# A change to a kernel

A Trainium2 kernel in Tile for eight cores. Each change is traced through the code before it is run; then its result is given, and at the end why.

## The inputs

From the reference program:

~~~python
kernel_name = 'mk_xattn_ffn_d2_seqx_r8_ab98fc'
~~~

The reference program's inputs, by name, type and shape, before any split over the cores:

~~~text
x: bfloat16 [16, 56, 128]
ctx_1024: bfloat16 [16, 1500, 128]
L0_xattn_Wq: bfloat16 [128, 128]
L0_xattn_bq: bfloat16 [128]
L0_xattn_Wk: bfloat16 [128, 128]
L0_xattn_bk: bfloat16 [128]
L0_xattn_Wv: bfloat16 [128, 128]
L0_xattn_bv: bfloat16 [128]
L0_xattn_Wo: bfloat16 [128, 128]
L0_ffn_w_gate: bfloat16 [384, 128]
L0_ffn_w_up: bfloat16 [384, 128]
L0_ffn_w_down: bfloat16 [128, 384]
L1_xattn_Wq: bfloat16 [128, 128]
L1_xattn_Wk: bfloat16 [128, 128]
L1_xattn_Wv: bfloat16 [128, 128]
L1_xattn_gru_wih: bfloat16 [384, 128]
L1_xattn_gru_whh: bfloat16 [384, 128]
L1_xattn_gru_bih: bfloat16 [384]
L1_xattn_gru_bhh: bfloat16 [384]
L1_xattn_slot_norm_w: bfloat16 [128]
L1_xattn_input_norm_w: bfloat16 [128]
L1_ffn_Wg: bfloat16 [8, 128, 512]
L1_ffn_Wu: bfloat16 [8, 128, 512]
L1_ffn_Wd: bfloat16 [8, 512, 128]
~~~

## The kernel

This version passes the check below. Parts that the changes do not touch are left out, as marked.

~~~python
import concourse.bass as bass
import concourse.bass_isa as bass_isa
import concourse.tile as tile
from concourse import mybir
F32 = mybir.dt.float32
BF = mybir.dt.bfloat16
I16 = mybir.dt.int16
U16 = mybir.dt.uint16
I32 = mybir.dt.int32
AX = mybir.AxisListType
OP = mybir.AluOpType
AF = mybir.ActivationFunctionType
ET = mybir.EngineType
GROUPS = [list(range(8))]
B, N, M, D = 2, 56, 1500, 128
NT = B * N
CP, CC = 125, 12
QMAX = 32767.0
S0 = 8 ** -0.5
S1 = 128 ** -0.5
LARGE = 1e28
BOOST = (1.0, 0.0)
QB = 10.0
WARM = 5
FILL = (0.07, 0.15, 8.0)
PEC = (3, 6, 9, 11)
MAGIC, NA, NB = 0x5F376908, 1.5008789, 1.5000006
EPS_HI = 9.98377799987793e-07
EPS_LO = 1e-6 - EPS_HI
ALL8 = ("core_a", "core_b", "hbm")
class Sched:
    LAT = {("V", "V"): 0.13, ("P", "P"): 0.0, ("A", "A"): 0.17, ("G", "G"): 0.1}
    LAT1 = {("V", "V"): 0.18, ("P", "P"): 0.0, ("A", "A"): 0.17, ("G", "G"): 0.1, ("V", "P"): 0.15, ("A", "P"): 0.17, ("A", "V"): 0.15,
            ("V", "A"): 0.14, ("G", "V"): 0.09, ("V", "G"): 0.18}
    def __init__(self, lats=None):
        self.lats = lats or self.LAT
        self.ops, self.wr, self.rd, self.base = [], {}, {}, 0.0
    def op(self, eng, dur, fn, r=(), w=(), t0=0.0, boost=0.0):
        i = len(self.ops)
        deps = set()
        for k in r:
            deps.update(self.wr.get(k, ()))
        for k in w:
            deps.update(self.wr.get(k, ()))
            deps.update(self.rd.get(k, ()))
        for k in w:
            self.wr[k], self.rd[k] = [i], []
        for k in r:
            self.rd.setdefault(k, []).append(i)
        deps.discard(i)
        self.ops.append(dict(e=eng, d=dur, f=fn, deps=deps, t0=t0, boost=boost + self.base))
    def lat(self, a, b):
        return self.lats.get((a["e"], b["e"]), 0.2)
    def run(self, fill=None):
        n = len(self.ops)
        succ = [[] for _ in range(n)]
# ... lines 57 to 66 left out
        for i in avail:
            ready[i] = self.ops[i]["t0"]
        order = []
        while avail:
            best = None
            for i in avail:
                o = self.ops[i]
                st = max(ready[i], free.get(o["e"], 0.0))
                if best is None or st < best:
                    best = st
            engs = {self.ops[i]["e"] for i in avail if max(ready[i], free.get(self.ops[i]["e"], 0.0)) <= best + 1e-9}
# ... lines 78 to 90 left out
            for j in succ[i]:
                left[j] -= 1
                ready[j] = max(ready.get(j, self.ops[j]["t0"]), end + self.lat(o, self.ops[j]))
                if left[j] == 0:
                    avail.append(j)
        order.sort(key=lambda q: (self.ops[q]["st"], q))
        done, out = set(), []
        def put(q):
            if q in done:
                return
            done.add(q)
            for d in sorted(self.ops[q]["deps"]):
                put(d)
            out.append(q)
# ... lines 105 to 107 left out
        for q in out:
            o = self.ops[q]
            if fill is not None and o["e"] == "P":
                at = max(at, fill[3])
                while o["st"] - at > fill[2]:
# ... lines 113 to 118 left out
def dv(n, mode=1.0):
    return 0.062 + n / 960.0 / mode
def ap_(n):
    return 0.051 + n / 1200.0
def as_(n):
    return 0.093 + n / 1200.0
def gp(n):
    return 0.1 + n / 550.0
def mm(n, k=1):
    return 0.06 + k * max(0.05, n / 1400.0)
def input_shard_spec():
    return {
        "x": (ALL8, None, None),
        "ctx_1024": (ALL8, None, None),
        "L0_ffn_w_gate": (ALL8, None),
        "L0_ffn_w_up": (ALL8, None),
        "L0_ffn_w_down": (ALL8, None),
    }
def kernel(tc, ins, outs):
    nc = tc.nc
    vec, act, pool_e, pe, sp = nc.vector, nc.scalar, nc.gpsimd, nc.tensor, nc.sync
    ins = {k: v[tuple(slice(None) for _ in v.shape)] for k, v in ins.items()}
    out = outs[0][:, :, :]
    with tc.sbuf_pool(name="const", bufs=1) as cst:
        act.preload_act_table(AF.Exp)
        x_sb = cst.tile([NT, D], BF, name="x_sb")
        ctx = cst.tile([CP, B, CC, D], BF, name="ctx")
        wsm = cst.tile([128, 7, 128], BF, name="wsm")
        rows = cst.tile([4, 128], BF, name="rows")
# ... lines 148 to 156 left out
        lw = cst.tile([48, 3, 128], BF, name="lw")
# ... lines 158 to 164 left out
        wgru = cst.tile([128, 6, 128], BF, name="wgru")
        sp.dma_start(out=wgru[:, 0:3], in_=ins["L1_xattn_gru_wih"].rearrange("(c p) h -> p c h", p=128))
        sp.dma_start(out=wgru[:, 3:6], in_=ins["L1_xattn_gru_whh"].rearrange("(c p) h -> p c h", p=128))
        brow = cst.tile([6, 128], BF, name="brow")
        sp.dma_start(out=brow[0:3, :], in_=ins["L1_xattn_gru_bih"].rearrange("(c p) -> c p", p=128))
        sp.dma_start(out=brow[3:6, :], in_=ins["L1_xattn_gru_bhh"].rearrange("(c p) -> c p", p=128))
        mg = cst.tile([128, 8, 512], BF, name="mg")
        mu = cst.tile([128, 8, 512], BF, name="mu")
        md = cst.tile([128, 8, 4, 128], BF, name="md")
# ... lines 174 to 178 left out
        def T(shape, dt, name):
            return cst.tile(shape, dt, name=name)
        idb, idf = T([128, 128], BF, "idb"), T([128, 128], F32, "idf")
        m16, hmask = T([128, 16], F32, "m16"), T([128, 8], F32, "hmask")
        mx, warm = T([128, 1], F32, "mx"), T([128, 1], F32, "warm")
        V4L = CC * 128
        v4 = [T([128, 4 * V4L + 32], BF, f"v4_{b}") for b in range(B)]
        onesm, ones = T([128, 160], BF, "onesm"), T([128, 128], BF, "ones")
        ctxT = [T([128, CC, 128], BF, f"ctxT{b}") for b in range(B)]
        kT = T([128, B, CC, 128], BF, "kT")
        cols, wT = T([128, 4], F32, "cols"), T([128, 4, 128], BF, "wT")
        qbd = T([128, B, 8, N], BF, "qbd")
        oT = T([128, NT], BF, "oT")
# ... lines 192 to 200 left out
        def rsqrt(S, v, p, k, r, w, boost=0.0):
            uid[0] += 1
            n = f"rq{uid[0]}"
            ti, y, hw, t = T([p, k], I32, n + "i"), T([p, k], F32, n + "y"), T([p, k], F32, n + "w"), T([p, k], F32, n + "t")
            S.op("V", 0.07, lambda: vec.tensor_scalar(out=ti[:], in0=v.bitcast(I32), scalar1=1, scalar2=None,
                                                      op0=OP.logical_shift_right), r=[r], w=[n + "i"], boost=boost)
            S.op("V", 0.07, lambda: vec.tensor_scalar(out=hw[:], in0=v, scalar1=-0.5, scalar2=None, op0=OP.mult),
                 r=[r], w=[n + "w"], boost=boost)
            S.op("V", 0.07, lambda: vec.tensor_scalar(out=y[:].bitcast(I32), in0=ti[:], scalar1=-1.0, scalar2=float(MAGIC),
                                                      op0=OP.mult, op1=OP.add), r=[n + "i"], w=[n + "y"], boost=boost)
            for j, c in enumerate((NA, NB)):
                if k == 1:
                    S.op("V", 0.07, lambda: vec.scalar_tensor_tensor(out=t[:], in0=y[:], scalar=hw[:, 0:1], in1=y[:],
                                                                     op0=OP.mult, op1=OP.mult),
                         r=[n + "y", n + "w"], w=[n + "t"], boost=boost)
                else:
                    S.op("V", 0.07, lambda: vec.tensor_tensor(out=t[:], in0=y[:], in1=hw[:], op=OP.mult),
                         r=[n + "y", n + "w"], w=[n + "t"], boost=boost)
                    S.op("V", 0.07, lambda: vec.tensor_tensor(out=t[:], in0=t[:], in1=y[:], op=OP.mult),
                         r=[n + "y"], w=[n + "t"], boost=boost)
                S.op("V", 0.07, lambda c=c: vec.scalar_tensor_tensor(out=y[:], in0=t[:], scalar=c, in1=y[:], op0=OP.add,
                                                                     op1=OP.mult),
                     r=[n + "t"], w=[n + "y"] + ([w] if j else []), boost=boost)
            return y
        def center(S, src, dst, r, w, wr, name, both=False):
            k = 2 if both else 1
            st, mv, ve = T([NT, 6], F32, name + "_st"), T([NT, 2], F32, name + "_mv"), T([NT, k], F32, name + "_ve")
            S.op("V", 0.2, lambda: vec.bn_stats(out=st[:], in_=src[:]), r=[r], w=[f"{name}st"])
            S.op("V", 0.075, lambda: vec.bn_aggr(out=mv[:], in_=st[:]), r=[f"{name}st"], w=[f"{name}mv"])
            S.op("V", 0.07, lambda: vec.tensor_scalar(out=ve[:, 0:1], in0=mv[:, 1:2], scalar1=1e-5, scalar2=None, op0=OP.add),
                 r=[f"{name}mv"], w=[name + "vea"])
            if both:
                S.op("V", 0.07, lambda: vec.tensor_scalar(out=ve[:, 1:2], in0=mv[:, 1:2], scalar1=1.0 + 1e-6, scalar2=1e-11,
                                                          op0=OP.mult, op1=OP.add), r=[f"{name}mv"], w=[name + "veb"])
            S.op("V", 0.0, None, r=[name + "vea", name + "veb"], w=[name + "ve"])
            y = rsqrt(S, ve[:], NT, k, name + "ve", wr)
            S.op("V", 0.2, lambda: vec.tensor_scalar(out=dst[:], in0=src[:], scalar1=mv[:, 0:1], scalar2=None,
                                                     op0=OP.subtract), r=[r, f"{name}mv"], w=[w])
            return y
        def cp(eng, out_, in_):
            (act.copy if eng == "A" else vec.tensor_copy)(out_, in_)
        def vmul(out_, in0, s1, s2=None, op0=OP.mult, op1=None):
            if op1 is None:
                vec.tensor_scalar(out=out_, in0=in0, scalar1=s1, scalar2=s2, op0=op0)
            else:
                vec.tensor_scalar(out=out_, in0=in0, scalar1=s1, scalar2=s2, op0=op0, op1=op1)
        with tc.psum_pool(name="psA", bufs=1) as psA:
            SC = [psA.tile([128, 2, 512], F32, name=f"sc{i}", bufs=1) for i in range(3)]
            TR = psA.tile([128, 512], F32, name="tr", bufs=1)
            o_ps = psA.tile([128, 512], F32, name="o", bufs=1)
            S = Sched(Sched.LAT1)
            for k, t0 in (("x", 2.0), ("ctx00", 2.9), ("Wq", 3.2), ("Wk", 3.3), ("ctx01", 5.3), ("Wv", 5.3), ("bq", 4.6),
                          ("ctx1", 5.4), ("lw", 6.2), ("rows", 7.4), ("Wo", 8.0), ("L1w", 8.5), ("gru", 9.0), ("brow", 10.0)):
                S.op("D", 0.0, None, w=[k], t0=t0)
            def mk_id():
                pool_e.memset(idb[:], 1.0)
                pool_e.affine_select(out=idb[:], in_=idb[:], pattern=[[-1, 128]], compare_op=OP.is_equal, fill=0.0,
                                     base=0, channel_multiplier=1)
            S.op("G", 0.4, mk_id, w=["idb"], t0=1.95, boost=50)
            def mk_m16():
                pool_e.memset(m16[:], 1.0)
                pool_e.affine_select(out=m16[:], in_=m16[:], pattern=[[-8, 16]], compare_op=OP.is_ge, fill=0.0,
                                     base=0, channel_multiplier=1)
                pool_e.affine_select(out=m16[:], in_=m16[:], pattern=[[8, 16]], compare_op=OP.is_ge, fill=0.0,
                                     base=7, channel_multiplier=-1)
                pool_e.tensor_tensor(out=hmask[:], in0=m16[:, 0:8], in1=m16[:, 8:16], op=OP.add)
                pool_e.memset(mx[:], 0.0)
                pool_e.tensor_copy(out=idf[:], in_=idb[:])
            S.op("G", 0.9, mk_m16, r=["idb"], w=["m16", "idf", "mx"], boost=40)
            def mk_ones():
                vec.memset(onesm[:], 0.0)
                vec.memset(onesm[:].rearrange("p (j x) -> p j x", x=40)[:, :, 0:8], 1.0)
                vec.memset(ones[:], 1.0)
                vec.memset(dcol[:], 1.0 / D)
                for b in range(B):
                    vec.memset(ctxT[b][:, :, 125:128], 0.0)
                    vec.memset(pnT[b][:, :, 125:128], 0.0)
            S.op("V", 0.4, mk_ones, w=["ones"], boost=50)
            def v4z(eng, b, g):
                eng.memset(v4[b][:, 0:4 * V4L].bitcast(F32).rearrange("p (j x) -> p j x", j=4)[:, :, 256 * g:256 * g + 256], 0.0)
            for g in range(3):
                S.op("G", 0.9, lambda g=g: v4z(pool_e, 0, g), r=["idf"] + ([f"v40{g - 1}m"] if g else []), w=[f"v40{g}m"], boost=30)
            S.op("G", 2.7, lambda: pool_e.memset(v4[1][:].bitcast(F32), 0.0), r=["v402m"], w=["v410m", "v411m", "v412m"])
            def tpose(dst, src, np_, nf, ps, pk, r, w, eng, boost=0.0):
                tv = ps.bitcast(BF)[0:nf, 0:np_]
                S.op("P", mm(np_, 1), lambda: pe.transpose(out=tv, in_=src, identity=idb[0:np_, 0:np_]), r=r + ["idb"], w=[pk],
                     boost=boost)
                S.op(eng, ap_(np_), lambda: cp(eng, dst, tv), r=[pk], w=w, boost=boost)
            def ctx_t(b, lo, n, ps, pk, eng, r, boost=0.0):
                tv = ps.bitcast(BF).rearrange("p (c m) -> p c m", m=128)
                def f():
                    for c in range(n):
                        pe.transpose(out=tv[:, c, 0:CP], in_=ctx[:, b, lo + c, :], identity=idb[0:CP, 0:CP])
                S.op("P", 0.02 + 0.105 * n, f, r=[r, "idb"], w=[pk], boost=boost)
                S.op(eng, 0.093 + 0.104 * n if eng == "A" else 0.08 + 0.065 * n,
                     lambda: cp(eng, ctxT[b][:, lo:lo + n, 0:CP], tv[:, 0:n, 0:CP]), r=[pk, "ones"],
                     w=[f"cT{b}{g}" for g in range(lo // 4, (lo + n) // 4)], boost=boost)
            def k_proj(b, g, ps, pk, eng):
                S.op("P", mm(512), lambda: pe.matmul(ps, lhsT=wT[:, 1, :], rhs=ctxT[b][:, 4 * g:4 * g + 4, :], start=True, stop=True),
                     r=["WkT", f"cT{b}{g}"], w=[pk])
                S.op(eng, 0.48 if eng == "A" else 0.6, lambda: cp(eng, kT[:, b, 4 * g:4 * g + 4, :].rearrange("p c m -> p (c m)"), ps),
                     r=[pk], w=[f"k{b}{g}"])
            def v_proj(b, g, ps, pk, eng):
                dg = v4[b][:].rearrange("p (j x) -> p j x", x=V4L + 8)[:, :, 0:V4L].rearrange("p j (c q) -> p j c q", q=32)
                def f():
                    for c in range(4):
                        pe.matmul(ps[0:CP, 128 * c:128 * c + 128], lhsT=ctxT[b][:, 4 * g + c, 0:CP], rhs=wT[:, 2, :],
                                  start=True, stop=True)
                S.op("P", mm(128, 4), f, r=["WvT", f"cT{b}{g}"], w=[pk])
                S.op(eng, 0.6, lambda: cp(eng, dg[0:CP, :, 16 * g:16 * g + 16, 0:8],
                                          ps[0:CP, :].rearrange("p (c j d) -> p j c d", j=4, d=8)),
                     r=[pk, f"v4{b}{g}m"], w=[f"v{b}{g}"])
            xc, xcT, y0, dg0 = T([NT, D], BF, "xc"), T([128, NT], BF, "xcT"), T([NT, D], BF, "y0"), T([NT, NT], BF, "dg0")
            S.base = QB
            ctx_t(0, 0, 4, SC[0][:, 0], "sc0", "V", "ctx00", 2)
            rs0 = center(S, x_sb, xc, "x", "xc", "rs0", "ln0")
            tpose(wT[:, 0, :], wsm[:, 0, :], 128, 128, SC[1][:, 0], "sc1", ["Wq"], ["WqT"], "A", boost=6)
            tv0 = o_ps[:].bitcast(BF)
            S.op("P", mm(112), lambda: pe.transpose(out=tv0[:, 0:NT], in_=xc[:], identity=idb[0:NT, 0:NT]), r=["xc", "idb"], w=["o"], boost=6)
            S.op("A", ap_(112), lambda: act.copy(xcT[:], tv0[:, 0:NT]), r=["o"], w=["xcT"], boost=6)
            S.op("P", mm(128), lambda: pe.matmul(o_ps[0:NT, 0:128], lhsT=xcT[:], rhs=wT[:, 0, :], start=True, stop=True),
                 r=["xcT", "WqT"], w=["o"], boost=6)
            S.op("A", ap_(128), lambda: act.copy(y0[:], o_ps[0:NT, 0:128]), r=["o"], w=["y0"], boost=6)
            S.op("V", 0.1, lambda: vmul(dg0[:], idb[0:NT, 0:NT], rs0[:, 0:1]), r=["rs0", "idb"], w=["dg0"], boost=6)
            S.op("P", mm(112), lambda: pe.matmul(o_ps[:, 0:NT], lhsT=y0[:], rhs=dg0[:], start=True, stop=True), r=["y0", "dg0"], w=["o"],
                 boost=6)
            S.op("P", 0.05, lambda: pe.transpose(out=SC[0][:, 1].bitcast(BF)[:, 0:1], in_=rows[0:1, :],
                                                 identity=idb[0:1, 0:1]), r=["bq", "idb"], w=["sc0"])
            S.op("V", 0.06, lambda: vec.tensor_copy(out=cols[:, 0:1], in_=SC[0][:, 1].bitcast(BF)[:, 0:1]),
                 r=["sc0"], w=["cols0"])
            def mk_q(b):
                vec.scalar_tensor_tensor(
                    out=qbd[:, b], in0=o_ps[:, b * N:(b + 1) * N].unsqueeze(1).to_broadcast([128, 8, N]),
                    scalar=cols[:, 0:1], in1=hmask[:].unsqueeze(2).to_broadcast([128, 8, N]), op0=OP.add, op1=OP.mult)
            S.op("V", 0.6, lambda: mk_q(0), r=["o", "cols0", "m16"], w=["qbd0"], boost=6)
            S.op("V", 0.6, lambda: mk_q(1), r=["o", "cols0", "m16"], w=["qbd1"], boost=-QB)
            tpose(wT[:, 1, :], wsm[:, 1, :], 128, 128, TR[:], "tr", ["Wk"], ["WkT"], "A", boost=2)
            k_proj(0, 0, SC[1][:, 0], "sc1", "A")
            S.base = 0.0
            ctx_t(0, 4, 8, SC[2][:, 0], "sc2", "V", "ctx01")
            tpose(wT[:, 2, :], wsm[:, 2, :], 128, 128, TR[:], "tr", ["Wv"], ["WvT"], "V")
            S.base = 4.0
            v_proj(0, 0, TR[:], "tr", "V")
            k_proj(0, 1, TR[:], "tr", "V")
            k_proj(0, 2, TR[:], "tr", "V")
            v_proj(0, 1, TR[:], "tr", "V")
            v_proj(0, 2, TR[:], "tr", "V")
            ctx_t(1, 0, 8, TR[:], "tr", "V", "ctx1")
            k_proj(1, 0, TR[:], "tr", "V")
            ctx_t(1, 8, 4, TR[:], "tr", "V", "ctx1")
            k_proj(1, 1, TR[:], "tr", "V")
            v_proj(1, 0, TR[:], "tr", "V")
            k_proj(1, 2, TR[:], "tr", "V")
            v_proj(1, 1, TR[:], "tr", "V")
            v_proj(1, 2, TR[:], "tr", "V")
            S.base = 0.0
            NP = 12
            P_ = [T([CP, 2, 2, 4, N], BF, f"p{i}") for i in range(NP)]
            dsum = [T([CP, 2, 2, 4, N], BF, f"dsum{b}") for b in range(B)]
            rc = T([128, B, N], F32, "rc")
            def col_tiles(lhs, src, lo, start, stop):
                for j in range(4):
                    for g in range(4):
                        pe.matmul(o_ps[32 * g:32 * g + 32, lo:lo + N], lhsT=lhs(j, g), rhs=src[:, g // 2, g % 2, j, :],
                                  start=(start and j == 0), stop=(stop and j == 3),
                                  tile_position=(0, 32 * g), skip_group_check=True)
            one = lambda j, g: onesm[0:CP, 32 * j:32 * j + 32]
            def attend_chunk(i):
                b, c = i // CC, i % CC
                s, p, sk = SC[i % 3], P_[i % NP], [f"sc{i % 3}"]
                pk = f"p{i % NP}"
                def sc_():
                    for r in range(2):
                        rw = slice(64 * r, 64 * r + 64)
                        pe.matmul(s[:, r, 0:448], lhsT=kT[rw, b, c, :], rhs=qbd[rw, b].rearrange("p h n -> p (h n)"),
                                  start=True, stop=True)
                S.op("P", 0.4, sc_, boost=0.5 * (2 * CC - i), r=[f"k{b}{c // 4}", f"qbd{b}"], w=sk)
                S.op("A", 0.8, lambda: act.activation(out=p[:].rearrange("p r g j n -> p r (g j n)"), in_=s[0:CP, :, 0:448],
                                                      func=AF.Exp, scale=S0), r=sk, w=[pk])
                ok = "o"
                S.op("P", 0.25, lambda: col_tiles(
                    lambda j, g: v4[b][0:CP, j * V4L + c * 128 + 32 * g:j * V4L + c * 128 + 32 * g + 32], p, 0, c == 0, c == CC - 1),
                    r=[pk, f"v{b}{c // 4}"], w=[ok])
                fl = "p r g j n -> p (r g j n)"
                if c in PEC:
                    S.op("P", 0.25, lambda: col_tiles(one, p, N, False, c == CC - 1), r=[pk, "ones"] + [f"ds{b}"] * (c == CC - 1), w=[ok])
                elif c >= 1:
                    a_, ak = (P_[(i - 1) % NP], f"p{(i - 1) % NP}") if c == 1 else (dsum[b], f"ds{b}")
                    S.op("V", 0.53, lambda: vec.tensor_tensor(out=dsum[b][:].rearrange(fl), in0=a_[:].rearrange(fl),
                                                              in1=p[:].rearrange(fl), op=OP.add), r=[pk, ak], w=[f"ds{b}"])
                if c == CC - 2:
                    S.op("P", 0.25, lambda: col_tiles(one, dsum[b], N, False, False), r=[f"ds{b}", "ones"], w=[ok])
                if c == CC - 1:
                    S.op("V", 0.42, lambda: vec.reciprocal(out=rc[:, b], in_=o_ps[:, N:2 * N]), r=[ok], w=[f"rc{b}"])
                    S.op("V", 0.13, lambda: vec.tensor_tensor(out=oT[:, b * N:(b + 1) * N], in0=o_ps[:, 0:N], in1=rc[:, b],
                                                              op=OP.mult), r=[ok, f"rc{b}"], w=[f"oT{b}"])
            for i in range(CC):
                attend_chunk(i)
            for i in range(CC, 2 * CC):
                attend_chunk(i)
            for b in range(B):
                S.op("A", 1.4, lambda b=b: act.activation(out=csq[:, b], in_=ctxT[b][:], func=AF.Square), r=[f"p{k}" for k in range(NP)], w=[f"csq{b}"])
            nb = 12
            wv = lw[:].rearrange("p c (k i) -> p (c k) i", i=32)
            am, q0, r_, s_, inv, sh, sl = (T([48, nb], F32, "lq_" + n_) for n_ in ("am", "q0", "r", "s", "inv", "sh", "sl"))
            bc = lambda a_: a_[:].unsqueeze(2).to_broadcast([48, nb, 32])
            lq1, lt1, le1 = T([48, nb, 32], BF, "lq_q1"), T([48, nb, 32], F32, "lq_t1"), T([48, nb, 32], F32, "lq_e1")
            lqi, ldq = T([48, nb, 32], I16, "lq_qi"), T([48, 3, 128], BF, "lq_dq")
            wl = T([128, 3, 48], BF, "wl")
            S.op("V", 0.47, lambda: vec.tensor_reduce(out=am[:], in_=wv, axis=AX.X, op=OP.max, apply_absolute_value=True),
                 r=["lw"], w=["am"], t0=13.0)
            S.op("V", 0.07, lambda: vmul(q0[:], am[:], 1.0 / 7.0), r=["am"], w=["q0"])
            S.op("V", 0.07, lambda: vec.scalar_tensor_tensor(out=r_[:], in0=q0[:], scalar=-8.0, in1=am[:], op0=OP.mult, op1=OP.add),
                 r=["q0", "am"], w=["r_"])
            S.op("V", 0.07, lambda: vec.tensor_tensor(out=r_[:], in0=r_[:], in1=q0[:], op=OP.add), r=["q0"], w=["r_"])
            S.op("V", 0.07, lambda: vec.scalar_tensor_tensor(out=s_[:], in0=r_[:], scalar=1.0 / 7.0, in1=q0[:], op0=OP.mult, op1=OP.add),
                 r=["r_", "q0"], w=["s_"])
            S.op("V", 0.07, lambda: vmul(s_[:], s_[:], 1e-12, op0=OP.max), w=["s_"])
            S.op("V", 0.16, lambda: vec.reciprocal(out=inv[:], in_=s_[:]), r=["s_"], w=["inv"])
            S.op("V", 0.07, lambda: vec.tensor_scalar(out=sh[:].bitcast(I32), in0=s_[:].bitcast(I32), scalar1=-256, scalar2=None,
                                                      op0=OP.bitwise_and), r=["s_"], w=["sh"])
            S.op("V", 0.07, lambda: vec.tensor_tensor(out=sl[:], in0=s_[:], in1=sh[:], op=OP.subtract), r=["sh"], w=["sl"])
            pt = pool_e.tensor_tensor
            def f():
                pt(out=lq1[:], in0=wv, in1=bc(inv), op=OP.mult)
                pt(out=lt1[:], in0=lq1[:], in1=bc(sh), op=OP.mult)
                pt(out=le1[:], in0=wv, in1=lt1[:], op=OP.subtract)
                pt(out=lt1[:], in0=lq1[:], in1=bc(sl), op=OP.mult)
                pt(out=le1[:], in0=le1[:], in1=lt1[:], op=OP.subtract)
                pt(out=le1[:], in0=le1[:], in1=bc(inv), op=OP.mult)
                pt(out=lqi[:], in0=lq1[:], in1=le1[:], op=OP.add)
            S.op("G", 5.6, f, r=["inv", "sl", "sh", "lw"], w=["lqi"])
            S.op("V", 0.2, lambda: vmul(lqi[:], lqi[:], 7.0, -8.0, OP.min, OP.max), w=["lqi"])
            S.op("V", 0.47, lambda: vec.tensor_tensor(out=ldq[:].rearrange("p c (k i) -> p (c k) i", i=32), in0=lqi[:], in1=bc(s_),
                                                      op=OP.mult), r=["lqi", "s_"], w=["ldq"])
            tb = TR[:].bitcast(BF)
            def f():
                for i in range(3):
                    pe.transpose(out=tb[:, i * 48:(i + 1) * 48], in_=ldq[:, i, :], identity=idb[0:48, 0:48])
                pe.transpose(out=tb[:, 160:288], in_=wsm[:, 3, :], identity=idb[:])
                pe.transpose(out=tb[:, 144:148], in_=rows[:], identity=idb[0:4, 0:4])
                pe.transpose(out=tb[:, 148:154], in_=brow[:], identity=idb[0:6, 0:6])
            S.op("P", 0.5, f, r=["ldq", "Wo", "rows", "brow"], w=["tr"], boost=4)
            def f():
                vec.tensor_copy(out=wl[:].rearrange("p c k -> p (c k)"), in_=tb[:, 0:144])
                vec.tensor_copy(out=wT[:, 3, :], in_=tb[:, 160:288])
                vec.tensor_copy(out=cols[:, 1:4], in_=tb[:, 145:148])
                vec.tensor_copy(out=c6[:], in_=tb[:, 148:154])
            S.op("V", 0.5, f, r=["tr"], w=["c6", "cols"], boost=4)
            S.op("V", 0.07, lambda: vec.tensor_tensor(out=gb[:, 0:2], in0=c6[:, 0:2], in1=c6[:, 3:5], op=OP.add), r=["c6"], w=["gba"])
            S.op("V", 0.07, lambda: vmul(gb[:, 0:2], gb[:, 0:2], 0.5), r=["gba"], w=["gbb"])
            S.op("V", 0.07, lambda: vmul(gb[:, 3:4], c6[:, 5:6], 0.5), r=["c6"], w=["gbc"])
            S.op("V", 0.07, lambda: vec.tensor_tensor(out=gb[:, 2:3], in0=c6[:, 2:3], in1=gb[:, 3:4], op=OP.add), r=["gbc"], w=["gbd"])
            S.op("V", 0.14, lambda: vec.tensor_copy(out=sel[:], in_=idf[0:4, 3:4].to_broadcast([4, 128])), r=["idf"], w=["sel"], t0=12.0)
            bvc = T([128, NT], BF, "bvc")
            S.op("V", 0.1, lambda: vec.tensor_copy(out=bvc[:], in_=cols[:, 1:2].to_broadcast([128, NT])), r=["cols"], w=["bvc"])
# ... lines 457 to 467 left out
        ps_cm = tc.psum_pool(name="psB", bufs=1)
        ps = ps_cm.__enter__()
        BK = [ps.tile([128, 512], F32, name=f"bk{i}", bufs=1) for i in range(8)]
        S = Sched()
        x1, xc1, xn1 = T([NT, D], F32, "x1"), T([NT, D], F32, "xc1"), T([NT, D], F32, "xn1")
        ax = T([NT, 1], F32, "ax")
        def amax(S, dst, src, r, w, n):
            S.op("V", dv(n), lambda: vec.tensor_reduce(out=dst[:], in_=src, axis=AX.X, op=OP.max, apply_absolute_value=True), r=r, w=[w])
        def first_norm(S, name):
            def f():
                pe.matmul(BK[0][0:NT, 0:128], lhsT=bvc[:], rhs=wT[:, 3, :], start=True, stop=False)
                pe.matmul(BK[0][0:NT, 0:128], lhsT=oT[:], rhs=wT[:, 3, :], start=False, stop=True)
            S.op("P", mm(128, 2), f, w=["b0"])
            S.op("V", dv(128), lambda: vec.tensor_tensor(out=x1[:], in0=BK[0][0:NT, 0:128], in1=x_sb[:], op=OP.add), r=["b0"], w=["x1"])
            rs1 = center(S, x1, xc1, "x1", "xc1", "rs1", name)
            amax(S, ax, xc1[:], ["xc1"], "ax", 128)
            S.op("V", 0.07, lambda: vec.tensor_tensor(out=mx[0:NT, :], in0=ax[:], in1=rs1[:], op=OP.mult), r=["ax", "rs1"], w=["mx"])
            S.op("V", 0.13, lambda: vmul(xn1[:], xc1[:], rs1[:, 0:1]), r=["rs1", "xc1"], w=["xn1"])
            S.op("P", 0.3, lambda: pe.transpose(out=BK[1][:, 0:NT], in_=xn1[:], identity=idf[0:NT, 0:NT]), r=["xn1"], w=["b1"])
        first_norm(S, "ln1")
        rmx, rmn, okk, flag0 = T([128, 1], F32, "rmx"), T([128, 1], F32, "rmn"), T([128, 1], F32, "okk"), T([1, 1], I32, "flag0")
        onef = T([128, 1], F32, "onef")
        S.op("V", 0.06, lambda: vec.memset(onef[:], 1.0), w=["onef"], boost=3)
        S.op("V", 0.18, lambda: vec.tensor_reduce(out=rmx[:], in_=rc[:], axis=AX.XY, op=OP.max), w=["rmx"], boost=3)
        S.op("V", 0.18, lambda: vec.tensor_reduce(out=rmn[:], in_=rc[:], axis=AX.XY, op=OP.min), w=["rmn"], boost=3)
        S.op("V", 0.07, lambda: vec.tensor_scalar(out=rmx[:], in0=rmx[:], scalar1=LARGE, scalar2=None, op0=OP.is_le), w=["rmx"], boost=3)
        S.op("V", 0.07, lambda: vec.scalar_tensor_tensor(out=okk[:], in0=rmn[:], scalar=1.0 / LARGE, in1=rmx[:], op0=OP.is_ge, op1=OP.mult),
             r=["rmx", "rmn"], w=["okk"], boost=3)
        S.op("P", 0.1, lambda: pe.matmul(BK[2][0:1, 0:1], lhsT=okk[:], rhs=onef[:], start=True, stop=True), r=["okk", "onef"], w=["b2"], boost=3)
        S.op("V", 0.07, lambda: vec.tensor_scalar(out=flag0[:], in0=BK[2][0:1, 0:1], scalar1=127.5, scalar2=None, op0=OP.is_lt), r=["b2"],
             w=["flag0"], boost=3)
# ... lines 499 to 501 left out
        with tc.If(fv > 0):
# ... lines 503 to 552 left out
            S = Sched()
# ... lines 554 to 556 left out
        S = Sched(Sched.LAT1)
# ... lines 558 to 560 left out
            def f():
                pool_e.partition_all_reduce(red[:], src_max, channels=128, reduce_op=bass_isa.ReduceOp.max)
                with tc.collective(replica_groups=GROUPS, shared_outs=[ev[:]], sems=1, stream=name) as cc:
                    (recv,) = cc.sems
                    inc = cc.remote_dma_broadcast_einops(ev[:], red[:], remote_sem=recv, repeat="R p f -> S p R f")
                    cc.wait_inc(recv, inc, acquire=[ev[:]])
            S.op("G", 0.4, f, r=[r], w=[name + "g"])
            S.op("D", 0.3, None, r=[name + "g"], w=[name + "e"])
            S.op("V", 0.08, lambda: vec.tensor_scalar(out=j8[:], in0=ev[:, :, 0], scalar1=1.0 / QMAX, scalar2=1e-12, op0=OP.mult,
                                                      op1=OP.max, accum_out=s[:]), r=[name + "e"], w=[name + "s"])
# ... lines 571 to 579 left out
            def f(k=k, w8=w8):
                wf = w8[:].rearrange("p r f -> p (r f)")
                for c in range(3):
                    pe.matmul(BK[2 + k][:, c * NT:(c + 1) * NT], lhsT=wf[:, 128 * c:128 * c + 128], rhs=xq[:], start=True, stop=True)
            S.op("P", mm(112, 3), f, r=["xq"] + ["mgt"] * k, w=[f"b{2 + k}"])
            if k == 0:
                S.op("V", dv(W3), lambda: vec.tensor_reduce(out=mgt[:], in_=BK[2][:, 0:W3], axis=AX.X, op=OP.max, apply_absolute_value=True),
                     r=["b2"], w=["mgt"])
# ... lines 588 to 597 left out
        S.op("V", 0.48, lambda: vec.scalar_tensor_tensor(out=ga[:], in0=gq[:], scalar=-1.0, in1=gq[:], op0=OP.mult, op1=OP.max), r=["gq"], w=["ga"])
# ... lines 599 to 603 left out
        S.op("V", 0.24, lambda: vec.tensor_tensor(out=sgn[:], in0=sgg[:], in1=sgu[:], op=OP.mult), r=["sgg", "sgu"], w=["sgn"])
        S.op("V", 0.24, lambda: vmul(sgq[:], th[:], 32768.0, 32768.0, OP.mult, OP.add), r=["th"], w=["sgq"])
        S.op("V", 0.48, lambda: vec.tensor_tensor_reduce(out=g2[:], in0=ga[:], in1=sgq[:], scale=sgs[:, 0:1], scalar=0.0, op0=OP.mult,
                                                         op1=OP.max, accum_out=m2[:]), r=["ga", "sgs", "sgq"], w=["g2", "m2"])
        s2, i2 = gscale(m2[:], "g2x", "m2")
        S.op("V", 0.3, lambda: vmul(g2q[:], g2[:], i2[:, 0:1]), r=["g2xi", "g2"], w=["g2q"])
        S.op("V", 0.07, lambda: vec.tensor_tensor(out=c2[:], in0=s2[:], in1=su[:], op=OP.mult), r=["g2xs", "gus"], w=["c2"])
        S.op("V", 0.48, lambda: vec.tensor_tensor_reduce(out=o2[:], in0=g2q[:], in1=ua[:], scale=c2[:, 0:1], scalar=0.0, op0=OP.mult,
                                                         op1=OP.max, accum_out=m3[:]), r=["g2q", "c2", "ua"], w=["o2", "m3"])
        s3, i3 = gscale(m3[:], "g3x", "m3")
        S.op("V", 0.42, lambda: vec.tensor_tensor(out=o2s[:], in0=o2[:], in1=sgn[:], op=OP.mult), r=["o2", "sgn"], w=["o2s"])
# ... lines 615 to 617 left out
        def f():
            for c in range(3):
                pe.matmul(BK[0][0:NT, 0:128], lhsT=od[:, c * NT:(c + 1) * NT], rhs=wd8[:, :, :, c].rearrange("p r o -> p (r o)"),
                          start=(c == 0), stop=(c == 2))
        S.op("P", mm(128, 3), f, r=["od"], w=["b0"])
        S.op("V", dv(128), lambda: vec.tensor_tensor(out=x2[:], in0=BK[0][0:NT, 0:128], in1=x1[:], op=OP.add), r=["b0", "x1"], w=["x2"])
        wk1 = T([128, 128], BF, "wk1")
        PB = BK[4]
        def f():
            for i in range(6):
                pe.transpose(out=PB[:].bitcast(BF)[:, i * 128:(i + 1) * 128], in_=wgru[:, i, :], identity=idb[:])
        S.op("P", mm(128, 6), f, w=["b4"])
        def f():
            tv = PB[:].bitcast(BF)
            act.copy(wgT[:, 0:5].rearrange("p c m -> p (c m)"), tv[:, 0:640])
            act.mul(wgT[:, 5], tv[:, 640:768], 0.5)
        S.op("A", 0.8, f, r=["b4"], w=["wgT"])
        S.op("P", mm(128), lambda: pe.matmul(PB[:, 0:128], lhsT=sel[:], rhs=rows[:], start=True, stop=True), r=["sel"], w=["b4"])
        S.op("V", 0.2, lambda: vec.tensor_tensor(out=wk1[:], in0=wsm[:, 5, :], in1=PB[:, 0:128], op=OP.mult), r=["b4"], w=["wk1"])
# ... lines 637 to 641 left out
        def f():
            for b in range(B):
                for c in range(CC):
                    pe.matmul(BK[7][:, b * CC + c:b * CC + c + 1], lhsT=csq[:, b, c, :], rhs=dcol[:], start=True, stop=True)
        S.op("P", 1.0, f, w=["b7"])
        S.op("V", 0.1, lambda: vec.tensor_scalar(out=cms[:], in0=BK[7][0:CP, 0:B * CC], scalar1=1e-6, scalar2=None, op0=OP.add),
             r=["b7"], w=["cms"])
        crs = rsqrt(S, cms[:], CP, B * CC, "cms", "crs")
        for b in range(B):
# ... lines 651 to 653 left out
            for h in range(2):
                k = 4 + (2 * b + h) % 3
                tv = BK[k][:].bitcast(BF).rearrange("p (c m) -> p c m", m=128)
                def f(b=b, h=h, tv=tv):
                    for c in range(6):
                        pe.transpose(out=tv[:, c, 0:CP], in_=pn[b][:, 6 * h + c, 0:128], identity=idb[0:CP, 0:CP])
# ... lines 660 to 665 left out
        HB = [[T([128, N], BF, f"hb{b}_{i}") for i in range(2)] for b in range(B)]
        HF = [[T([128, N], F32, f"hf{b}_{i}") for i in range(2)] for b in range(B)]
        HL, hqT = T([128, NT], F32, "HL"), T([128, NT], BF, "hqT")
        epsr = T([2, N], BF, "epsr")
        LT = {}
        def L(shape, dt, nm, b):
            if (nm, b) not in LT:
                LT[nm, b] = T(shape, dt, f"{nm}_{b}")
            return LT[nm, b]
        def slot_iter(S, it, b, safe):
# ... lines 676 to 679 left out
            K = lambda n_: f"{n_}_{b}"
# ... lines 681 to 687 left out
                S.op("V", 0.1, lambda: vec.tensor_tensor(out=sq[:], in0=hb[:], in1=hb[:], op=OP.mult), r=[hk], w=[K("sq")])
                S.op("P", 0.03, lambda: pe.matmul(S1_[0:N, 400:401], lhsT=sq[:], rhs=dcol[:], start=True, stop=True), r=[K("sq")], w=[sk[1]],
                     boost=1.0)
                S.op("V", 0.07, lambda: vec.tensor_scalar(out=ms[:], in0=S1_[0:N, 400:401], scalar1=1e-6, scalar2=None, op0=OP.add),
                     r=[sk[1]], w=[K("ms")], boost=1.0)
# ... lines 693 to 699 left out
            E_, A_ = [L([CP, N, 6], BF, f"e{hf}", b) for hf in range(2)], [L([CP, N, 6], BF, f"a{hf}", b) for hf in range(2)]
            su_, ru = su_all[:, it, b, :], L([CP, 12], BF, "ru", b)
            for hf in range(2):
                def f(hf=hf):
                    for c in range(6):
                        pe.matmul(views[hf][:, c, :], lhsT=pnT[b][:, 6 * hf + c, :], rhs=qa[:], start=True, stop=True)
# ... lines 706 to 710 left out
                    def f(sv=sv, mxs=mxs, sbt=sbt, ev=ev):
                        vec.tensor_reduce(out=mxs[:], in_=sv, axis=AX.X, op=OP.max)
                        vec.tensor_tensor(out=sbt[:], in0=sv, in1=mxs[:].unsqueeze(2).to_broadcast([CP, 6, N]), op=OP.subtract)
                        act.activation(out=ev, in_=sbt[:], func=AF.Exp, scale=S1)
# ... lines 715 to 717 left out
                S.op("V", 0.42, lambda hf=hf, ev=ev: vec.tensor_reduce(out=su_[:, 6 * hf:6 * hf + 6], in_=ev, axis=AX.X, op=OP.add),
                     r=[K(f"e{hf}")], w=[f"su{it}{b}{hf}"])
            def f():
                with nc.allow_low_precision("bf16 reciprocal for a bf16 product"):
                    vec.reciprocal(out=ru[:], in_=su_)
            S.op("V", 0.14, f, r=[f"su{it}{b}0", f"su{it}{b}1"], w=[K("ru")])
            for hf in range(2):
                S.op("V", 0.24, lambda hf=hf: vec.tensor_tensor(
                    out=A_[hf][:], in0=E_[hf][:], in1=ru[:, 6 * hf:6 * hf + 6].unsqueeze(1).to_broadcast([CP, N, 6]), op=OP.mult),
                    r=[K("ru"), K(f"e{hf}")], w=[K(f"a{hf}")])
# ... lines 728 to 732 left out
            def f():
                pe.matmul(S0_[:, 400:456], lhsT=ones[0:2, :], rhs=epsr[:], start=True, stop=False)
                for c in range(CC):
                    pe.matmul(S0_[:, 400:456], lhsT=ru[:, c:c + 1].to_broadcast([CP, 128]), rhs=E_[c // 6][:, :, c % 6], start=False,
                              stop=(c == CC - 1))
            S.op("P", 0.5, f, r=[K("ru"), K("e0"), K("e1"), "epsr"], w=[sk[0] + "d"])
            for hf in range(2):
                def f(hf=hf):
                    for c in range(6):
                        pe.matmul(M0[:, 0:N], lhsT=pn[b][:, 6 * hf + c, :], rhs=A_[hf][:, :, c], start=(hf == 0 and c == 0),
                                  stop=(hf == 1 and c == 5))
# ... lines 744 to 746 left out
            S.op("V", 0.13, lambda: vec.tensor_tensor(out=uT[:], in0=M0[:, 0:N], in1=rd[:], op=OP.mult), r=[mk + "u", K("rd")], w=[K("uT")])
            def f():
                for g, (lo, k) in enumerate(((56, 0), (168, 2), (112, 1))):
                    pe.matmul(M0[:, lo:lo + N], lhsT=wgT[:, 3 + k], rhs=hb[:], start=True, stop=False)
                    pe.matmul(M0[:, lo:lo + N], lhsT=wx[:, 128 * k:128 * k + 128], rhs=uT[:], start=False, stop=True)
# ... lines 752 to 758 left out
            S.op("V", 0.13, lambda: vec.tensor_tensor(out=n1[:], in0=tr_[:], in1=hnh[:], op=OP.mult), r=[K("tr_"), K("hnh")], w=[K("n1")])
            S.op("V", 0.13, lambda: vec.tensor_tensor(out=n2[:], in0=M0[:, 168:224], in1=n1[:], op=OP.add), r=[K("n1"), mk + "u"], w=[K("n2")])
# ... lines 761 to 766 left out
            S.op("V", 0.13, lambda: vec.tensor_tensor(out=md_[:], in0=om[:], in1=nn[:], op=OP.mult), r=[K("om"), K("nn")], w=[K("md_")])
            if it == 2:
                S.op("V", 0.13, lambda: vec.tensor_tensor(out=HL[:, b * N:(b + 1) * N], in0=md_[:], in1=zh[:], op=OP.add),
                     r=[K("md_"), K("zh")], w=[f"HL{b}"])
            else:
                S.op("V", 0.13, lambda: vec.tensor_tensor(out=nb_[:], in0=md_[:], in1=zh[:], op=OP.add), r=[K("md_"), K("zh")], w=[nk])
                S.op("G", 0.26, lambda: pool_e.tensor_tensor(out=nf[:], in0=md_[:], in1=zh[:], op=OP.add), r=[K("md_"), K("zh")], w=[nk + "f"])
        def slot_start(S, i=0):
            S.op("P", 0.3, lambda: pe.transpose(out=BK[1][:, 0:NT], in_=h0[:], identity=idf[0:NT, 0:NT]), r=["h0"], w=["b1"])
            for b in range(B):
                S.op("A", 0.1, lambda b=b: act.copy(HB[b][i][:], BK[1][:, b * N:(b + 1) * N]), r=["b1"], w=[f"h{b}{i}"])
                S.op("A", 0.1, lambda b=b: act.copy(HF[b][i][:], BK[1][:, b * N:(b + 1) * N]), r=["b1"], w=[f"h{b}{i}f"])
        def slot_end(S):
            S.op("P", 0.3, lambda: pe.transpose(out=BK[6][0:NT, 0:128], in_=HL[:], identity=idf[:]), r=["HL0", "HL1"], w=["b6x"])
            S.op("V", 0.2, lambda: vec.tensor_tensor(out=x3[:], in0=BK[6][0:NT, 0:128], in1=x2[:], op=OP.add), r=["b6x"], w=["x3"])
# ... lines 782 to 787 left out
        def f():
            vec.memset(mhalf[:], -0.5)
            vec.memset(epsr[:], EPS_LO)
            vec.memset(epsr[0:1, :], EPS_HI)
        S.op("V", 0.3, f, w=["mhalf", "epsr"])
        slot_start(S)
        S.base = 0.0
# ... lines 795 to 798 left out
        S.base = 0.0
        slot_end(S)
        smx, smn, ok1, flag1 = T([CP, 1], F32, "smx"), T([CP, 1], F32, "smn"), T([CP, 1], F32, "ok1"), T([1, 1], I32, "flag1")
        sk = [f"su{it}{b}{hf}" for it in range(3) for b in range(2) for hf in range(2)]
        S.op("V", 0.14, lambda: vec.tensor_reduce(out=smx[:], in_=su_all[:].rearrange("p i b c -> p (i b c)"), axis=AX.X, op=OP.max),
             r=sk, w=["smx"], boost=3)
# ... lines 805 to 817 left out
        with tc.If(fv1 > 0):
            S = Sched()
            slot_start(S, 1)
            S.run()
            with tc.For_i(0, 3, 1):
                S = Sched()
# ... lines 824 to 831 left out
            S = Sched()
            slot_end(S)
            S.run()
        S = Sched()
# ... lines 836 to 849 left out
        SI = [T([128, 4 * NT], F32, f"si{i}") for i in range(3)]
        HH = [T([128, 4, NT], BF, f"hh{i}") for i in range(3)]
# ... lines 852 to 854 left out
                def f(e=e, bk=bk, w_=w_):
                    for c in range(4):
                        pe.matmul(BK[bk][:, c * NT:(c + 1) * NT], lhsT=w_[:, e, 128 * c:128 * c + 128], rhs=x3T[:], start=True, stop=True)
# ... lines 858 to 861 left out
            def f(e=e, j=j):
                for c in range(4):
                    pe.matmul(BK[6][0:NT, 0:128], lhsT=HH[j][:, c, :], rhs=md[:, e, c, :], start=(e == 0 and c == 0), stop=(e == 7 and c == 3))
# ... lines 865 to 877 left out
~~~

## The check

Each version is built for the chip and then run in the instruction-level simulator with its race detector on. The run must end, and the outputs must be finite and agree with the reference within bounds. A version can fail by a data race, a semaphore race, a deadlock, NaN or inf, wrong values, a read of memory that it has not written, or a refusal by the build. The simulator fills memory that was never written with NaN and refuses most reads of bytes that still belong to an earlier tile. Tile gives a tile its slot at its first write; tiles of one tag take their slots in the order in which the code first writes them, while other ready work may be reordered; a deadlock over slots is found when the kernel is built. The race detector takes semaphore waits and drains, with what follows from them, as order. Queue order serves between TensorE's matmuls and transposes, except in the row-tile case below; on another engine it does not order a compute instruction's write after an earlier compute instruction's read, whatever the distance. It also counts as data races, when nothing orders them, two engines on one PSUM bank and 32-partition quadrant, reads included; two matmuls from different row tiles of one tiling mode into one bank and quadrant; and two Pool instructions in which different Q7 cores both read or both write the same 16 partitions, the cores being counted from each operand's start partition. A wait on an engine's compute instruction covers its earlier compute instructions. Most reads of SBUF or PSUM bytes last written under another tensor's name are refused, padding included.

## Change 1, to the kernel above

~~~diff
--- before.py
+++ after.py
@@ -23,6 +23,7 @@
 QB = 10.0
 WARM = 5
 FILL = (0.07, 0.15, 8.0)
+SIDE = (3, 6)
 PEC = (3, 6, 9, 11)
 MAGIC, NA, NB = 0x5F376908, 1.5008789, 1.5000006
 EPS_HI = 9.98377799987793e-07
@@ -339,20 +340,13 @@
             S.base = 0.0
             ctx_t(0, 4, 8, SC[2][:, 0], "sc2", "V", "ctx01")
             tpose(wT[:, 2, :], wsm[:, 2, :], 128, 128, TR[:], "tr", ["Wv"], ["WvT"], "V")
-            S.base = 4.0
+            S.base = 10.0
+            k_proj(0, 1, TR[:], "tr", "V")
+            S.base = 6.0
             v_proj(0, 0, TR[:], "tr", "V")
-            k_proj(0, 1, TR[:], "tr", "V")
             k_proj(0, 2, TR[:], "tr", "V")
             v_proj(0, 1, TR[:], "tr", "V")
             v_proj(0, 2, TR[:], "tr", "V")
-            ctx_t(1, 0, 8, TR[:], "tr", "V", "ctx1")
-            k_proj(1, 0, TR[:], "tr", "V")
-            ctx_t(1, 8, 4, TR[:], "tr", "V", "ctx1")
-            k_proj(1, 1, TR[:], "tr", "V")
-            v_proj(1, 0, TR[:], "tr", "V")
-            k_proj(1, 2, TR[:], "tr", "V")
-            v_proj(1, 1, TR[:], "tr", "V")
-            v_proj(1, 2, TR[:], "tr", "V")
             S.base = 0.0
             NP = 12
             P_ = [T([CP, 2, 2, 4, N], BF, f"p{i}") for i in range(NP)]
@@ -365,37 +359,69 @@
                                   start=(start and j == 0), stop=(stop and j == 3),
                                   tile_position=(0, 32 * g), skip_group_check=True)
             one = lambda j, g: onesm[0:CP, 32 * j:32 * j + 32]
+            ring = [0]
+            def side(k):
+                s, sk = SC[ring[0] % 3], f"sc{ring[0] % 3}"
+                ring[0] += 1
+                S.base = 14.0
+                tv = s[:].rearrange("p a f -> p (a f)").bitcast(BF).rearrange("p (c m) -> p c m", m=128)
+                def f():
+                    if k == 0:
+                        for c in range(CC):
+                            pe.transpose(out=tv[:, c, 0:CP], in_=ctx[:, 1, c, :], identity=idb[0:CP, 0:CP])
+                    else:
+                        for g in range(2):
+                            pe.matmul(s[:, g], lhsT=wT[:, 1, :], rhs=ctxT[1][:, 4 * g:4 * g + 4, :], start=True, stop=True)
+                S.op("P", (0.8, 0.6)[k], f, r=(["ctx1", "idb"], ["cT10", "cT11"])[k], w=[sk])
+                for g in range(2):
+                    if k == 0:
+                        f = lambda g=g: vec.tensor_copy(ctxT[1][:, 8 * g:8 + 4 * g, 0:CP], tv[:, 8 * g:8 + 4 * g, 0:CP])
+                        S.op("V", (0.6, 0.35)[g], f, r=[sk, "ones"], w=(["cT10", "cT11"], ["cT12"])[g])
+                    else:
+                        f = lambda g=g: vec.tensor_copy(kT[:, 1, 4 * g:4 * g + 4, :].rearrange("p c m -> p (c m)"), s[:, g])
+                        S.op("V", 0.6, f, r=[sk], w=[f"k1{g}"])
+                S.base = 0.0
             def attend_chunk(i):
                 b, c = i // CC, i % CC
-                s, p, sk = SC[i % 3], P_[i % NP], [f"sc{i % 3}"]
+                s, p, sk = SC[ring[0] % 3], P_[i % NP], [f"sc{ring[0] % 3}"]
+                ring[0] += 1
                 pk = f"p{i % NP}"
                 def sc_():
                     for r in range(2):
                         rw = slice(64 * r, 64 * r + 64)
                         pe.matmul(s[:, r, 0:448], lhsT=kT[rw, b, c, :], rhs=qbd[rw, b].rearrange("p h n -> p (h n)"),
                                   start=True, stop=True)
-                S.op("P", 0.4, sc_, boost=0.5 * (2 * CC - i), r=[f"k{b}{c // 4}", f"qbd{b}"], w=sk)
+                S.op("P", 0.4, sc_, boost=8 + 0.5 * (2 * CC - i), r=[f"k{b}{c // 4}", f"qbd{b}"], w=sk)
                 S.op("A", 0.8, lambda: act.activation(out=p[:].rearrange("p r g j n -> p r (g j n)"), in_=s[0:CP, :, 0:448],
                                                       func=AF.Exp, scale=S0), r=sk, w=[pk])
-                ok = "o"
+                ok, oc = f"o{b}", 2 * N * b
                 S.op("P", 0.25, lambda: col_tiles(
-                    lambda j, g: v4[b][0:CP, j * V4L + c * 128 + 32 * g:j * V4L + c * 128 + 32 * g + 32], p, 0, c == 0, c == CC - 1),
-                    r=[pk, f"v{b}{c // 4}"], w=[ok])
+                    lambda j, g: v4[b][0:CP, j * V4L + c * 128 + 32 * g:j * V4L + c * 128 + 32 * g + 32], p, oc, c == 0, c == CC - 1),
+                    r=[pk, f"v{b}{c // 4}"] + ["o0"] * (i == CC), w=[ok] + ["o"] * (i == 0))
                 fl = "p r g j n -> p (r g j n)"
                 if c in PEC:
-                    S.op("P", 0.25, lambda: col_tiles(one, p, N, False, c == CC - 1), r=[pk, "ones"] + [f"ds{b}"] * (c == CC - 1), w=[ok])
+                    S.op("P", 0.25, lambda: col_tiles(one, p, oc + N, False, c == CC - 1), r=[pk, "ones"] + [f"ds{b}"] * (c == CC - 1), w=[ok])
                 elif c >= 1:
                     a_, ak = (P_[(i - 1) % NP], f"p{(i - 1) % NP}") if c == 1 else (dsum[b], f"ds{b}")
                     S.op("V", 0.53, lambda: vec.tensor_tensor(out=dsum[b][:].rearrange(fl), in0=a_[:].rearrange(fl),
                                                               in1=p[:].rearrange(fl), op=OP.add), r=[pk, ak], w=[f"ds{b}"])
                 if c == CC - 2:
-                    S.op("P", 0.25, lambda: col_tiles(one, dsum[b], N, False, False), r=[f"ds{b}", "ones"], w=[ok])
+                    S.op("P", 0.25, lambda: col_tiles(one, dsum[b], oc + N, False, False), r=[f"ds{b}", "ones"], w=[ok])
                 if c == CC - 1:
-                    S.op("V", 0.42, lambda: vec.reciprocal(out=rc[:, b], in_=o_ps[:, N:2 * N]), r=[ok], w=[f"rc{b}"])
-                    S.op("V", 0.13, lambda: vec.tensor_tensor(out=oT[:, b * N:(b + 1) * N], in0=o_ps[:, 0:N], in1=rc[:, b],
+                    S.op("V", 0.42, lambda: vec.reciprocal(out=rc[:, b], in_=o_ps[:, oc + N:oc + 2 * N]), r=[ok], w=[f"rc{b}"], boost=10)
+                    S.op("V", 0.13, lambda: vec.tensor_tensor(out=oT[:, b * N:(b + 1) * N], in0=o_ps[:, oc:oc + N], in1=rc[:, b],
                                                               op=OP.mult), r=[ok, f"rc{b}"], w=[f"oT{b}"])
             for i in range(CC):
                 attend_chunk(i)
+                if i in SIDE:
+                    side(SIDE.index(i))
+                if i == SIDE[0]:
+                    S.base = 4.0
+                    v_proj(1, 0, TR[:], "tr", "V")
+                    k_proj(1, 2, TR[:], "tr", "V")
+                    v_proj(1, 1, TR[:], "tr", "V")
+                    v_proj(1, 2, TR[:], "tr", "V")
+                    S.base = 0.0
             for i in range(CC, 2 * CC):
                 attend_chunk(i)
             for b in range(B):
@@ -408,7 +434,7 @@
             lqi, ldq = T([48, nb, 32], I16, "lq_qi"), T([48, 3, 128], BF, "lq_dq")
             wl = T([128, 3, 48], BF, "wl")
             S.op("V", 0.47, lambda: vec.tensor_reduce(out=am[:], in_=wv, axis=AX.X, op=OP.max, apply_absolute_value=True),
-                 r=["lw"], w=["am"], t0=13.0)
+                 r=["lw"], w=["am"], t0=15.0)
             S.op("V", 0.07, lambda: vmul(q0[:], am[:], 1.0 / 7.0), r=["am"], w=["q0"])
             S.op("V", 0.07, lambda: vec.scalar_tensor_tensor(out=r_[:], in0=q0[:], scalar=-8.0, in1=am[:], op0=OP.mult, op1=OP.add),
                  r=["q0", "am"], w=["r_"])
~~~

### Trace

1. Hunks in order, with what each touches.
 - A constant `SIDE = (3, 6)`.
 - Batch-0 projections: `k_proj(0, 1, ...)` moves ahead of `v_proj(0, 0, ...)` on `TR`. The eight batch-1 calls on `TR` are removed.
 - A counter `ring` and a function `side(k)`. `side` takes one `SC` tile (two banks). For k=0 it makes 12 transposes and two copies into `ctxT[1]`; for k=1, two matmuls and two copies into `kT[:, 1, 0:8]`.
 - `attend_chunk` picks `SC` by `ring[0]`. The `o_ps` columns become `oc = 2 * N * b` (0 or 112), under the keys `o0`/`o1`.
 - The chunk loop calls `side` after chunks 3 and 6. After chunk 3 it also queues `v_proj(1,0)`, `k_proj(1,2)`, `v_proj(1,1)` and `v_proj(1,2)` on `TR`.
 - `t0` of `am` goes from 13.0 to 15.0, which is a start estimate only.

2. What orders the code. `Sched.op` makes an op depend on earlier-listed ops through its keys, and `put` emits dependencies first. Every dependency has a smaller list index, so the emission order has no cycle. Semaphores come from Tile according to the emitted order. A missing key can therefore give a wrong emission order, so keys are what to check. Parts of `run` are left out.

3. Batch-0 reorder. `k_proj(0,1)` reads `cT01` and `WkT`. `ctx_t(0, 4, 8, ...)` writes `range(1, 3)`, that is `cT01` and `cT02`, and is listed before it. The `tr` chain is now Wk, Wv, k01, v00, k02, v01, v02. Each link writes `tr` on PE and reads it on Vector, so the next writer waits for that copy. Sound.

4. `ring` by hand. Chunks 0 to 3 take ring 0 to 3: SC 0, 1, 2, 0. `side(0)` takes ring 4, SC[1]. Chunks 4, 5, 6 take 5, 6, 7: SC 2, 0, 1. `side(1)` takes ring 8, SC[2]. Chunk 7 takes 9, SC[0]; chunk 12 takes 14, SC[2]; chunk 23 takes 25, SC[1]. In `attend_chunk`, tile and key are both computed before `ring[0] += 1`, and so they are in `side`. They agree, and `s` and `sk` are locals that each closure keeps.

5. `side(0)` shapes. `s` is [128, 2, 512] fp32, so `tv` is 2048 bf16 as 16 slots of 128, 256 bytes each. Slots 0-7 fill bank 0 and slots 8-11 lie in bank 1; no transpose crosses a bank. The output is [128, 125] from `ctx[:, 1, c, :]` at [125, 128]. By the Trainium skill's PSUM page, a 2-byte transpose with an odd count zeroes the following half-word: here that is slot element 125, which is never copied (`0:CP`). The copy for g=0 spans `0:8`, and for g=1 `8:12`. All 12 chunks are covered.

6. Does anything read the padding of `ctxT[1]` unwritten? `side(1)` reads all 128 columns. `mk_ones` sets `ctxT[b][:, :, 125:128]` to 0.0 under `ones`, and both copies carry `r=[sk, "ones"]`. The readers follow those copies through `cT10` to `cT12`. Closed.

7. `side(1)` omits `WkT` from its reads. Can it be emitted before `wT[:, 1, :]` is written? It writes `sc2`, whose previous holder is chunk 4 (ring 5). Chunk 4 reads `k01`, and `k_proj(0,1)` reads `WkT`. The dependency is there transitively. Output `s[:, g]` is 512 fp32, one bank; lhsT is 128x128 and rhs has 4x128 columns. The destination `kT[:, 1, 4g:4g+4, :]` is 512 bf16 wide. Legal for PE and Vector.

8. Closures: `f` is passed to `S.op` as an object before being rebound, and the later lambdas bind `g=g`. No late binding is left.

9. Producers of batch 1. `k10` and `k11` come from `side(1)`, and `k12` from `k_proj(1,2)` reading `cT12`. `v10`, `v11`, `v12` come from the three `v_proj` calls, with `cT10` to `cT12` and memset keys `v410m` to `v412m`. All are listed before chunk 12, which first reads `k10`, `qbd1` and `v10`. The six removed K/V calls and two `ctx_t` calls are thus all replaced. `csq` reads every `p` key after chunk 23, hence after all of `ctxT[1]`.

10. Reuse of an `SC` tile. Chunk 6 writes `sc1` after `side(0)`; it depends on both readers of `sc1`, the two copies. In turn `side(0)` depends on chunk 1's Exp. `sc_` uses two row tiles, but r=0 goes to bank 0 and r=1 to bank 1. The ACT or Vector reader also stands between users of one tile. No row-tile clash arises.

11. `o_ps` now holds both batches in one bank: columns 0:112 and 112:224, of 512. `start` at chunk 12 clears the written bits of the whole bank for each quadrant g, batch 0's columns included. Can a batch-0 matmul follow it and overwrite its sum? Chunk 12 carries `["o0"] * (i == CC)`. The last writer of `o0` is chunk 11's `col_tiles(one, p, oc + N, ...)`, 11 being in `PEC`, and all `o0` writers chain. So every batch-0 matmul is emitted first, and Tile keeps queue order between two TensorE instructions of a bank.

12. Batch 0's `reciprocal` may be emitted after that clear. The PSUM page says that only bits are cleared and the bytes stay readable. `v_proj` already relies on it: four `start=True` matmuls share one bank and all four results are read.

13. Vector reading columns 0:112 while PE writes 112:224 is the same bank and quadrants. Is it a collision? Both are accesses of the one tile `o_ps`, and Tile serialises a same-bank pair of two engines within a tensor. Cost only, no race.

14. Batch 1's denominator, columns 168:224: the first write is chunk 15 (c=3) with start False. Chunk 12's clear left those bits clear, so it overwrites and later ones add. The same holds at batch 0 for columns 56:112. Chunk 0's `+ ["o"] * (i == 0)` makes the first `o0` write follow both `mk_q` reads of `o`; later `o0` writes chain from it.

15. `dsum` by hand for c: 1 adds chunk 0 and chunk 1, then 2, 4, 5, 7, 8, 10; at c=10 its `col_tiles` follows. With `PEC` the 12 chunks are each counted once. `oT` and `rc` use columns `oc` and `oc + N`, matching the writers.

16. The fill instruction's destination is in left-out lines; whether it touches `o_ps` columns 112:224 cannot be read, and nothing is assumed of it.

17. Weighing. No printed line yields a fault. The riskiest new access is chunk 12's `start=True` in the bank that holds batch 0's sums; `["o0"] * (i == CC)` closes it. The forecast is a pass, with the unseen fill as the remaining risk of wrong values.

Verdict before the run: it passes the check (chance of passing: 86 in 100).

### Result

The version passed the check.

## Why change 1 passed

A near version read memory that it had not written, or went out of bounds:

~~~text
concourse.bass_interp.WorkerFailure: Worker process crashed during simulation: 1 (exit code 1), 2 (exit code 1), 3 (exit code 1), 4 (exit code 1), 5 (exit code 1), 6 (exit code 1), 7 (exit code 1), 8 (exit code 1)
Worker 1 raised RuntimeError: Attempt to read data for sbuf tensor ctxT1_147 (id: 27) accessed memory that's uninitialized
(The other workers' errors are in this exception's `raised`, and on stderr.)
~~~

From that version to this one (the hunks that bear on the fault; 4 others are left out):

~~~diff
--- before.py
+++ after.py
@@ -341,14 +341,11 @@
             ctx_t(0, 4, 8, SC[2][:, 0], "sc2", "V", "ctx01")
             tpose(wT[:, 2, :], wsm[:, 2, :], 128, 128, TR[:], "tr", ["Wv"], ["WvT"], "V")
+            S.base = 10.0
+            k_proj(0, 1, TR[:], "tr", "V")
+            S.base = 6.0
             v_proj(0, 0, TR[:], "tr", "V")
-            S.base = 4.0
-            k_proj(0, 1, TR[:], "tr", "V")
+            k_proj(0, 2, TR[:], "tr", "V")
             v_proj(0, 1, TR[:], "tr", "V")
-            k_proj(0, 2, TR[:], "tr", "V")
             v_proj(0, 2, TR[:], "tr", "V")
-            v_proj(1, 0, TR[:], "tr", "V")
-            k_proj(1, 2, TR[:], "tr", "V")
-            v_proj(1, 1, TR[:], "tr", "V")
-            v_proj(1, 2, TR[:], "tr", "V")
             S.base = 0.0
             NP = 12
@@ -409,4 +416,11 @@
                 if i in SIDE:
                     side(SIDE.index(i))
+                if i == SIDE[0]:
+                    S.base = 4.0
+                    v_proj(1, 0, TR[:], "tr", "V")
+                    k_proj(1, 2, TR[:], "tr", "V")
+                    v_proj(1, 1, TR[:], "tr", "V")
+                    v_proj(1, 2, TR[:], "tr", "V")
+                    S.base = 0.0
             for i in range(CC, 2 * CC):
                 attend_chunk(i)
~~~

The easiest place to break was the listing order of batch 1's projections. In `Sched.op` a read depends only on writers already listed (`deps.update(self.wr.get(k, ()))`), while a later-listed write must follow earlier-listed readers (`self.rd.get(k, ())`). That rule comes from the code.

In the near version `v_proj(1, 0, ...)`, `k_proj(1, 2, ...)`, `v_proj(1, 1, ...)` and `v_proj(1, 2, ...)` stood before the chunk loop. `side(0)`, which writes `cT10`, `cT11` and `cT12`, was listed only inside the chunk loop. The projections therefore had no `cT1x` writer to wait for, and the copies into `ctxT[1]` were forced behind them. `mk_ones` fills only columns `125:128`, so columns `0:CP` were unwritten when read. The message names just that: uninitialized data in `ctxT1`. The reader is likely `v_proj(1, 0, ...)`, the first of the four on the `tr` chain; the message names no instruction.

Here `if i == SIDE[0]:` follows `side(SIDE.index(i))` in the same trip, i = 3. The four calls are listed after the copies, and all precede chunk 12, which reads `k10` and `v10`.

The other close place, chunk 12's `start` in the shared `o_ps` bank, is held by `["o0"] * (i == CC)`. The near message does not test it.

The trace in hindsight. Step 3 is false in one detail: it says that each link of the `tr` chain is read on Vector, but the `Wk` link's `tpose` passes `"A"`, so its copy is `act.copy` on ScalarE; the `tr` key orders it all the same. Steps 6 and 9 bear on the outcome: step 9 names `cT12` and the producers, and step 6 says "The readers follow those copies through `cT10` to `cT12`". Neither quotes the order of `side` before the four projections, the point on which the near version failed, so the closing is only partly argued; step 17 ranked the bank clear as riskier. Recounted: ring 4 gives SC[1], ring 8 SC[2], ring 14 SC[2], ring 25 SC[1]; `dsum` sums eight chunks and `PEC` four, 12 in all. Step 2 rests partly on the left-out part of `run`, and step 16 leaves the fill's destination open. The pass shows that neither doubt breaks the simulated check; it settles nothing about a chip.

To carry over. When a hand-written scheduler derives dependencies from listing order, check after moving a producer into a loop or helper that every consumer of its key is still listed after it; otherwise the read gets no dependency and the write is placed behind it.
